# A change to a kernel

A Trainium2 kernel in Tile. Each change is traced through the code before it is run; then its result is given, and at the end why.

## The kernel

This version passes the check below. Lines that stand in the diff are not repeated here, as marked.

~~~python
import math
from contextlib import ExitStack
import concourse.bass as bass
import concourse.tile as tile
from concourse import mybir
from concourse.masks import make_identity
from concourse._compat import with_exitstack
F32 = mybir.dt.float32
BF16 = mybir.dt.bfloat16
I32 = mybir.dt.int32
AF = mybir.ActivationFunctionType
ALU = mybir.AluOpType
AX = mybir.AxisListType
PSUM = bass.MemoryType.PSUM
EPS = 1e-5
Q = 127.0
MAGIC = 12582912.0
RSQRT_SEED = float(0x5F3759DF)
@with_exitstack
def xattn_ffn_kernel(
    ctx: ExitStack,
    tc: tile.TileContext,
    x: bass.AP,
    cT: bass.AP,
    wq: bass.AP,
    wk: bass.AP,
    wv: bass.AP,
    wo: bass.AP,
    gq: bass.AP,
    gk: bass.AP,
    w1T: bass.AP,
    b1: bass.AP,
    w2T: bass.AP,
    b2: bass.AP,
    out: bass.AP,
):
    nc = tc.nc
    P = 128
    B, S, C = x.shape
    CC, SK = cT.shape[1:]
    INNER = wq.shape[1]
# ... lines 42 to 61 stand in the diff
    def mm_tile(name):
# ... lines 63 to 83 stand in the diff
        j = small.tile([P, 16], I32, tag="rs_j", name="rs_j")[:rows, :n]
        t = small.tile([P, 16], F32, tag="rs_t", name="rs_t")[:rows, :n]
        u = small.tile([P, 16], F32, tag="rs_u", name="rs_u")[:rows, :n]
        nc.vector.tensor_scalar(a, ss, scale, EPS, ALU.mult, ALU.add)
        nc.vector.tensor_single_scalar(i, a.bitcast(I32), 1, ALU.logical_shift_right)
        nc.vector.tensor_scalar(j, i, -1.0, RSQRT_SEED, ALU.mult, ALU.add)
        g = j.bitcast(F32)
        for _ in range(3):
            nc.vector.scalar_tensor_tensor(t, g, -0.5, g, ALU.mult, ALU.mult)
            nc.vector.tensor_tensor(u, t, a, ALU.mult)
            nc.vector.scalar_tensor_tensor(y, u, 1.5, g, ALU.add, ALU.mult)
            g = y
    def layernorm_stats(src, mv):
# ... lines 97 to 126 stand in the diff
            in_=srcT[i * n_k * P : (i + 1) * n_k * P, :].rearrange("(k p) n -> p k n", p=P),
        )
        return st
    def weight_absmax(srcT, width, i, pm, absmax, tag):
        st = weight_piece(srcT, width, i, f"{tag}_max")
        nc.vector.tensor_reduce(pm[:, i : i + 1], st, AX.X, ALU.max, apply_absolute_value=True)
        if i == NP - 1:
            pm1 = small.tile([P, 1], F32, tag="pm1", name=f"pm1_{tag}")
            nc.vector.tensor_reduce(pm1, pm, AX.X, ALU.max)
# ... lines 136 to 142 stand in the diff
        (w1T, F, absw1, w1q.rearrange("p k n -> p (k n)"), "w1"),
        (w2T, C, absw2, w2q.rearrange("p k n -> p (k n)"), "w2"),
    ):
        pm = const.tile([P, NP], F32, name=f"pm_{tag}")
        for i in range(NP):
# ... lines 148 to 454 stand in the diff
    from concourse.bass_utils import run_bass_kernel_spmd
    given = {
        "x": inputs["x"],
        "ctxT": np.asarray(inputs["ctx_1024"]).transpose(0, 2, 1),
        "wq": inputs["L0_xattn_Wq"],
        "wk": inputs["L0_xattn_Wk"],
        "wv": inputs["L0_xattn_Wv"],
        "wo": inputs["L0_xattn_Wo"],
        "gq": inputs["L0_xattn_gq"],
        "gk": inputs["L0_xattn_gk"],
        "w1T": np.asarray(inputs["L0_ffn_W1"]).T,
        "b1": inputs["L0_ffn_B1"],
        "w2T": np.asarray(inputs["L0_ffn_W2"]).T,
        "b2": inputs["L0_ffn_B2"],
    }
    nc = bacc.Bacc("TRN2", target_bir_lowering=False, num_devices=1)
    arrays, args = {}, []
    for name, a in given.items():
        a = np.ascontiguousarray(a)
        arrays[f"in_{name}"] = a
        args.append(nc.dram_tensor(f"in_{name}", a.shape, mybir.dt.from_np(a.dtype), kind="ExternalInput").ap())
    shape = np.shape(inputs["x"])
    args.append(nc.dram_tensor("out_0", shape, F32, kind="ExternalOutput").ap())
    with tile.TileContext(nc) as tc:
        xattn_ffn_kernel(tc, *args)
    r = run_bass_kernel_spmd(nc, [arrays], core_ids=[0])
    return r.results[0]["out_0"]
~~~

## The check

Each version is built for the chip and then run in the instruction-level simulator with its race detector on. The run must end, and the outputs must be finite and agree with the reference within bounds. A version can fail by a data race, a semaphore race, a deadlock, NaN or inf, wrong values, a read of memory that it has not written, or a refusal by the build. The simulator fills memory that was never written with NaN and refuses most reads of bytes that still belong to an earlier tile. Tile gives a tile its slot at its first write; tiles of one tag take their slots in the order in which the code first writes them, while other ready work may be reordered; a deadlock over slots is found when the kernel is built.

## Change 1, to the kernel above

~~~diff
--- before.py
+++ after.py
@@ -42,20 +42,22 @@
     D = gq.shape[0]
     F = w1T.shape[1]
     KC, KCC, KF = C // P, CC // P, F // P
-    HG = 2
+    HG = 4
     NG = INNER // (HG * D)
     GW = HG * D
     NJ = 3
     SJ = SK // NJ
-    T = B * S
-    TH = T // 2
-    BH = B // 2
     BP = 2
+    NPAIR = B // BP
+    TP = BP * S
     NW = 512
     PIECE = 2048
     NP = KC * F // PIECE
     const = ctx.enter_context(tc.tile_pool(name="const", bufs=1))
-    small = ctx.enter_context(tc.tile_pool(name="small", bufs=4))
+    small = ctx.enter_context(tc.tile_pool(name="small", bufs=3))
+    wpool = ctx.enter_context(tc.tile_pool(name="wpool", bufs=1))
+    work = ctx.enter_context(tc.tile_pool(name="work", bufs=2))
+    ffn = ctx.enter_context(tc.tile_pool(name="ffn", bufs=1))
     ps_mm = ctx.enter_context(tc.tile_pool(name="ps_mm", bufs=3, space=PSUM))
     ps_tr = ctx.enter_context(tc.tile_pool(name="ps_tr", bufs=2, space=PSUM))
     ps_sc = ctx.enter_context(tc.tile_pool(name="ps_sc", bufs=3, space=PSUM))
@@ -63,21 +65,24 @@
         return ps_mm.tile([P, NW], F32, tag="mm", name=name)
     def tr_tile(name):
         return ps_tr.tile([P, NW], F32, tag="tr", name=name)
+    def trh_tile(name):
+        return ps_tr.tile([P, 2 * NW], BF16, tag="tr", name=name)
     ident = const.tile([P, P], F32, name="ident")
     make_identity(nc, ident)
+    ident_h = const.tile([P, P], BF16, name="ident_h")
+    nc.vector.tensor_copy(ident_h, ident)
     ones = const.tile([P, 1], F32, name="ones")
     nc.vector.memset(ones, 1.0)
     neg_magic = const.tile([P, 1], F32, name="neg_magic")
     nc.vector.memset(neg_magic, -MAGIC)
-    cT_sb = const.tile([P, B, KCC, SK], F32, name="cT_sb")
-    c_sb = const.tile([SJ, B, NJ, CC], F32, name="c_sb")
-    aT = const.tile([P, KC, T], F32, name="aT")
     gq_sb = const.tile([D, 1], F32, name="gq_sb")
     gk_sb = const.tile([D, 1], F32, name="gk_sb")
     w1q = const.tile([P, KC, F], BF16, name="w1q")
     w2q = const.tile([P, KF, C], BF16, name="w2q")
     absw1 = const.tile([P, 1], F32, name="absw1")
     absw2 = const.tile([P, 1], F32, name="absw2")
+    b1_sb = const.tile([S, F], F32, name="b1_sb")
+    b2_sb = const.tile([S, C], F32, name="b2_sb")
     def rsqrt(y, ss, rows, n, scale):
         a = small.tile([P, 16], F32, tag="rs_a", name="rs_a")[:rows, :n]
         i = small.tile([P, 16], I32, tag="rs_i", name="rs_i")[:rows, :n]
@@ -97,30 +102,40 @@
         st = small.tile([S, 6], F32, tag="bn", name="bn")
         nc.vector.bn_stats(out=st, in_=src)
         nc.vector.bn_aggr(out=mv, in_=st)
-    def quantize(t, src, absmax, rows):
+    def quant_scale(absmax, rows):
         s = small.tile([P, 1], F32, tag="qs", name="qs")[:rows]
         nc.vector.reciprocal(s, absmax)
         nc.vector.tensor_scalar(s, s, Q, None, ALU.mult)
-        nc.vector.tensor_scalar(t, src, s, MAGIC, ALU.mult, ALU.add)
-        nc.vector.tensor_scalar(t, t, MAGIC + Q, MAGIC - Q, ALU.min, ALU.max)
-    attn_pools = ExitStack()
-    wpool = attn_pools.enter_context(tc.tile_pool(name="wpool", bufs=2))
-    work = attn_pools.enter_context(tc.tile_pool(name="work", bufs=2))
-    stage = attn_pools.enter_context(tc.tile_pool(name="stage", bufs=1))
-    xnT = work.tile([P, KC, T], F32, name="xnT", bufs=1)
-    def load_group(g):
-        cols = bass.ts(g, GW)
+        return s
+    def load_wq(g):
         wq_t = wpool.tile([P, KC, GW], F32, tag="wq", name=f"wq_{g}")
-        wk_t = wpool.tile([P, KCC, GW], F32, tag="wk", name=f"wk_{g}")
+        nc.sync.dma_start(
+            out=wq_t, in_=wq[:, bass.ts(g % NG, GW)].rearrange("(k p) n -> p k n", p=P)
+        )
+        return wq_t
+    def load_wk(g):
+        wk_t = wpool.tile([P, KCC, GW], F32, tag="wk", name=f"wk_{g}", bufs=2)
+        nc.sync.dma_start(
+            out=wk_t, in_=wk[:, bass.ts(g % NG, GW)].rearrange("(k p) n -> p k n", p=P)
+        )
+        return wk_t
+    def load_wvo(g):
+        cols = bass.ts(g % NG, GW)
         wv_t = wpool.tile([P, KCC, GW], F32, tag="wv", name=f"wv_{g}")
         wo_t = wpool.tile([P, HG, C], F32, tag="wo", name=f"wo_{g}")
-        nc.sync.dma_start(out=wq_t, in_=wq[:, cols].rearrange("(k p) n -> p k n", p=P))
-        nc.sync.dma_start(out=wk_t, in_=wk[:, cols].rearrange("(k p) n -> p k n", p=P))
         nc.sync.dma_start(out=wv_t, in_=wv[:, cols].rearrange("(k p) n -> p k n", p=P))
         nc.sync.dma_start(out=wo_t, in_=wo[cols, :].rearrange("(h p) c -> p h c", p=P))
-        return wq_t, wk_t, wv_t, wo_t
+        return wv_t, wo_t
+    def load_ctx(b):
+        t = work.tile([P, KCC, SK], F32, tag="cT", name=f"cT_{b}", bufs=3)
+        nc.sync.dma_start(out=t, in_=cT[b].rearrange("(k p) s -> p k s", p=P))
+        return t
+    def load_x(p, tag):
+        t = work.tile([S, BP, C], F32, tag=tag, name=f"{tag}_{p}", bufs=1)
+        nc.sync.dma_start(out=t, in_=x[p * BP : (p + 1) * BP].rearrange("b s c -> s b c"))
+        return t
     def weight_piece(srcT, width, i, tag):
-        st = stage.tile([P, PIECE], F32, tag="stage", name=f"stage_{tag}_{i}")
+        st = ffn.tile([P, PIECE], F32, tag="hid", name=f"stage_{tag}_{i}")
         n_k = PIECE // width
         nc.sync.dma_start(
             out=st.rearrange("p (k n) -> p k n", n=width),
@@ -136,7 +151,8 @@
             nc.gpsimd.partition_all_reduce(absmax, pm1, P, bass.bass_isa.ReduceOp.max)
     def weight_quantize(srcT, width, i, absmax, dst, tag):
         st = weight_piece(srcT, width, i, f"{tag}_q")
-        quantize(st, st, absmax, P)
+        nc.vector.tensor_scalar(st, st, quant_scale(absmax, P), MAGIC, ALU.mult, ALU.add)
+        nc.vector.tensor_scalar(st, st, MAGIC + Q, MAGIC - Q, ALU.min, ALU.max)
         nc.scalar.activation(dst[:, bass.ts(i, PIECE)], st, AF.Identity, bias=neg_magic)
     weight_jobs = []
     for srcT, width, absmax, dst, tag in (
@@ -148,307 +164,342 @@
             weight_jobs.append(lambda a=(srcT, width, i, pm, absmax, tag): weight_absmax(*a))
         for i in range(NP):
             weight_jobs.append(lambda a=(srcT, width, i, absmax, dst, tag): weight_quantize(*a))
-    def first_layernorm(x_t, b0):
-        n = x_t.shape[1]
-        mv = small.tile([S, n, 2], F32, tag="mv", name=f"mv_{b0}")
-        for i in range(n):
+    def first_layernorm(p, x_t):
+        mv = small.tile([S, BP, 2], F32, tag="mv", name=f"mv_{p}")
+        for i in range(BP):
             layernorm_stats(x_t[:, i, :], mv[:, i, :])
-        rstd = small.tile([S, n], F32, tag="rstd", name=f"rstd_{b0}")
-        rsqrt(rstd, mv[:, :, 1], S, n, 1.0)
-        for i in range(n):
-            b = b0 + i
-            xi = x_t[:, i, :]
-            nc.vector.tensor_scalar(xi, xi, mv[:, i, 0:1], rstd[:, i : i + 1], ALU.subtract, ALU.mult)
-            pt = tr_tile(f"pxn_{b}")
+        rstd = small.tile([S, BP], F32, tag="rstd", name=f"rstd_{p}")
+        rsqrt(rstd, mv[:, :, 1], S, BP, 1.0)
+        xnT = work.tile([P, KC, TP], F32, tag="xnT", name=f"xnT_{p}")
+        for i in range(BP):
+            xn = ffn.tile([S, C], F32, tag="xn", name=f"xn_{p}_{i}")
+            nc.vector.tensor_scalar(
+                xn, x_t[:, i, :], mv[:, i, 0:1], rstd[:, i : i + 1], ALU.subtract, ALU.mult
+            )
+            pt = tr_tile(f"pxn_{p}_{i}")
             for k in range(KC):
-                nc.tensor.transpose(pt[:, k * S : (k + 1) * S], xi[:, k * P : (k + 1) * P], ident[:S, :S])
+                nc.tensor.transpose(pt[:, k * S : (k + 1) * S], xn[:, k * P : (k + 1) * P], ident[:S, :S])
             nc.scalar.copy(
-                xnT[:, :, b * S : (b + 1) * S], pt[:, : KC * S].rearrange("p (k s) -> p k s", s=S)
-            )
-    def context_rows(b):
+                xnT[:, :, i * S : (i + 1) * S], pt[:, : KC * S].rearrange("p (k s) -> p k s", s=S)
+            )
+        return xnT
+    def context_rows(b, cT_t):
+        c_t = work.tile([SJ, NJ, CC], F32, tag="c", name=f"c_{b}", bufs=3)
         for j0, j1 in ((0, 2), (2, 3)):
             pt = tr_tile(f"pc_{b}_{j0}")
             for j in range(j0, j1):
                 for k in range(KCC):
                     nc.tensor.transpose(
                         pt[:SJ, (j - j0) * CC + k * P : (j - j0) * CC + (k + 1) * P],
-                        cT_sb[:, b, k, j * SJ : (j + 1) * SJ], ident,
+                        cT_t[:, k, j * SJ : (j + 1) * SJ], ident,
                     )
             nc.scalar.copy(
-                c_sb[:, b, j0:j1, :].rearrange("p j c -> p (j c)"), pt[:SJ, : (j1 - j0) * CC]
-            )
-    def queries(g, half, wq_t):
-        qT = work.tile([D, HG, TH], F32, tag="qT", name=f"qT_{g}_{half}", bufs=3)
-        pss = ps_sc.tile([P, NW], F32, tag="sc", name=f"pss_{g}_{half}")
-        for h in range(HG):
-            pq = mm_tile(f"pq_{g}_{half}_{h}")
-            for k in range(KC):
-                nc.tensor.matmul(
-                    pq[:, :TH], wq_t[:, k, h * D : (h + 1) * D], xnT[:, k, bass.ts(half, TH)],
-                    start=(k == 0), stop=(k == KC - 1),
-                )
-            sq = work.tile([D, TH], F32, tag="qsq", name=f"qsq_{g}_{half}_{h}")
-            nc.scalar.activation(sq, pq[:, :TH], AF.Square)
-            nc.vector.tensor_scalar(qT[:, h, :], pq[:, :TH], gq_sb, None, ALU.mult)
-            for bb in range(BH):
-                col = bb * HG + h
-                nc.tensor.matmul(
-                    pss[:S, col : col + 1], sq[:, bb * S : (bb + 1) * S], ones, start=True, stop=True
-                )
-        rq = work.tile([S, BH * HG], F32, tag="rq", name=f"rq_{g}_{half}", bufs=3)
-        rsqrt(rq, pss[:S, : BH * HG], S, BH * HG, 1.0 / D)
+                c_t[:, j0:j1, :].rearrange("p j c -> p (j c)"), pt[:SJ, : (j1 - j0) * CC]
+            )
+        return c_t
+    def queries(G, wq_t, xnT):
+        qT = work.tile([D, HG, TP], F32, tag="qT", name=f"qT_{G}")
+        pss = ps_sc.tile([P, NW], F32, tag="sc", name=f"pss_{G}")
+        for h0 in range(0, HG, 2):
+            pq = mm_tile(f"pq_{G}_{h0}")
+            for h in range(h0, h0 + 2):
+                for k in range(KC):
+                    nc.tensor.matmul(
+                        pq[:, (h - h0) * TP : (h - h0 + 1) * TP], wq_t[:, k, h * D : (h + 1) * D],
+                        xnT[:, k, :], start=(k == 0), stop=(k == KC - 1),
+                    )
+            sq = work.tile([D, 2, TP], F32, tag="qsq", name=f"qsq_{G}_{h0}", bufs=1)
+            nc.scalar.activation(sq.rearrange("p h t -> p (h t)"), pq[:, : 2 * TP], AF.Square)
+            nc.vector.tensor_scalar(
+                qT[:, h0 : h0 + 2, :].rearrange("p h t -> p (h t)"), pq[:, : 2 * TP], gq_sb, None, ALU.mult
+            )
+            for h in range(h0, h0 + 2):
+                for i in range(BP):
+                    col = i * HG + h
+                    nc.tensor.matmul(
+                        pss[:S, col : col + 1], sq[:, h - h0, i * S : (i + 1) * S], ones,
+                        start=True, stop=True,
+                    )
+        rq = work.tile([S, BP * HG], F32, tag="rq", name=f"rq_{G}")
+        rsqrt(rq, pss[:S, : BP * HG], S, BP * HG, 1.0 / D)
         nc.vector.tensor_scalar(rq, rq, 1.0 / math.sqrt(D), None, ALU.mult)
         return qT, rq
-    def keys(g, b, wk_t):
-        kk = work.tile([SJ, NJ, GW], F32, tag="kk", name=f"kk_{g}_{b}", bufs=3)
-        for j0, j1 in ((0, 2), (2, 3)):
-            pk = mm_tile(f"pkk_{g}_{b}_{j0}")
-            for j in range(j0, j1):
-                for k in range(KCC):
-                    nc.tensor.matmul(
-                        pk[:SJ, (j - j0) * GW : (j - j0 + 1) * GW],
-                        cT_sb[:, b, k, j * SJ : (j + 1) * SJ], wk_t[:, k, :],
-                        start=(k == 0), stop=(k == KCC - 1),
-                    )
-            nc.scalar.copy(kk[:, j0:j1, :].rearrange("p j n -> p (j n)"), pk[:SJ, : (j1 - j0) * GW])
-        sq = work.tile([SJ, NJ, GW], F32, tag="ksq", name=f"ksq_{g}_{b}", bufs=1)
-        nc.gpsimd.tensor_tensor(sq, kk, kk, ALU.mult)
-        ss = small.tile([SJ, NJ * HG], F32, tag="kss", name=f"kss_{g}_{b}")
-        nc.vector.tensor_reduce(ss, sq.rearrange("p j (h d) -> p (j h) d", d=D), AX.X, ALU.add)
-        rk = small.tile([SJ, NJ * HG], F32, tag="rk", name=f"rk_{g}_{b}")
-        rsqrt(rk, ss, SJ, NJ * HG, 1.0 / D)
-        kv = kk.rearrange("p j (h d) -> p (j h) d", d=D)
-        nc.vector.tensor_tensor(kv, kv, rk.unsqueeze(2).to_broadcast([SJ, NJ * HG, D]), ALU.mult)
+    def keys(u, cT_t, wk_t):
+        kk = work.tile([SJ, NJ, GW], F32, tag="kk", name=f"kk_{u}")
+        ss = small.tile([SJ, NJ, HG], F32, tag="kss", name=f"kss_{u}")
+        for j in range(NJ):
+            pk = mm_tile(f"pkk_{u}_{j}")
+            for k in range(KCC):
+                nc.tensor.matmul(
+                    pk[:SJ, :GW], cT_t[:, k, j * SJ : (j + 1) * SJ], wk_t[:, k, :],
+                    start=(k == 0), stop=(k == KCC - 1),
+                )
+            nc.scalar.copy(kk[:, j, :], pk[:SJ, :GW])
+            sq = work.tile([SJ, GW], F32, tag="ksq", name=f"ksq_{u}_{j}")
+            nc.gpsimd.tensor_tensor(sq, kk[:, j, :], kk[:, j, :], ALU.mult)
+            nc.vector.tensor_reduce(ss[:, j, :], sq.rearrange("p (h d) -> p h d", d=D), AX.X, ALU.add)
+        rk = small.tile([SJ, NJ, HG], F32, tag="rk", name=f"rk_{u}")
+        rsqrt(rk.rearrange("p j h -> p (j h)"), ss.rearrange("p j h -> p (j h)"), SJ, NJ * HG, 1.0 / D)
+        for j in range(NJ):
+            kv = kk[:, j, :].rearrange("p (h d) -> p h d", d=D)
+            nc.vector.tensor_tensor(kv, kv, rk[:, j, :].unsqueeze(2).to_broadcast([SJ, HG, D]), ALU.mult)
         return kk
-    def keys_T(g, b, kk):
-        kT = work.tile([D, HG, SK], F32, tag="kT", name=f"kT_{g}_{b}")
+    def keys_T(u, kk):
+        kT = work.tile([D, HG, SK], F32, tag="kT", name=f"kT_{u}")
         for h in range(HG):
-            pk = tr_tile(f"pk_{g}_{b}_{h}")
+            pk = tr_tile(f"pk_{u}_{h}")
             for j in range(NJ):
                 nc.tensor.transpose(
                     pk[:, j * SJ : (j + 1) * SJ], kk[:, j, h * D : (h + 1) * D], ident[:SJ, :SJ]
                 )
-            nc.scalar.activation(kT[:, h, :], pk[:, :SK], AF.Copy, scale=gk_sb)
+            if h % 2:
+                nc.vector.tensor_scalar(kT[:, h, :], pk[:, :SK], gk_sb, None, ALU.mult)
+            else:
+                nc.scalar.activation(kT[:, h, :], pk[:, :SK], AF.Copy, scale=gk_sb)
         return kT
-    def attention_probs(g, b, qT, rq, kT):
+    def attention_probs(u, qT, rq, kT):
         probs = []
-        bb = b % BH
+        i = u % BP
         for h in range(HG):
-            sc = ps_sc.tile([P, NW], F32, tag="sc", name=f"sc_{g}_{b}_{h}")
+            sc = ps_sc.tile([P, NW], F32, tag="sc", name=f"sc_{u}_{h}")
             nc.tensor.matmul(
-                sc[:S, :SK], qT[:, h, bb * S : (bb + 1) * S], kT[:, h, :], start=True, stop=True
-            )
-            scale = rq[:, bb * HG + h : bb * HG + h + 1]
-            top = small.tile([S, 1], F32, tag="top", name=f"top_{g}_{b}_{h}")
+                sc[:S, :SK], qT[:, h, i * S : (i + 1) * S], kT[:, h, :], start=True, stop=True
+            )
+            scale = rq[:, i * HG + h : i * HG + h + 1]
+            top = small.tile([S, 1], F32, tag="top", name=f"top_{u}_{h}", bufs=4)
             nc.vector.tensor_reduce(top, sc[:S, :SK], AX.X, ALU.max, negate=True)
-            bias = small.tile([S, 1], F32, tag="bias", name=f"bias_{g}_{b}_{h}")
+            bias = small.tile([S, 1], F32, tag="bias", name=f"bias_{u}_{h}", bufs=4)
             nc.vector.tensor_tensor(bias, top, scale, ALU.mult)
-            p = work.tile([S, SK], F32, tag="p", name=f"p_{g}_{b}_{h}", bufs=3)
-            total = small.tile([S, 1], F32, tag="total", name=f"total_{g}_{b}_{h}")
+            p = work.tile([S, SK], F32, tag="p", name=f"p_{u}_{h}", bufs=5)
+            total = small.tile([S, 1], F32, tag="total", name=f"total_{u}_{h}", bufs=4)
             nc.scalar.activation(p, sc[:S, :SK], AF.Exp, bias=bias, scale=scale, accum_out=total)
-            inv = small.tile([S, 1], F32, tag="inv", name=f"inv_{g}_{b}_{h}")
+            inv = small.tile([S, 1], F32, tag="inv", name=f"inv_{u}_{h}", bufs=4)
             nc.vector.reciprocal(inv, total)
             nc.vector.tensor_scalar(p, p, inv, None, ALU.mult)
             probs.append(p)
         return probs
-    def probs_T(g, b, probs):
-        pT = work.tile([SJ, NJ, HG, S], F32, tag="pT", name=f"pT_{g}_{b}")
+    def probs_T(u, probs):
+        pT = work.tile([SJ, NJ, HG, S], F32, tag="pT", name=f"pT_{u}")
         for h in range(HG):
-            pp = tr_tile(f"pp_{g}_{b}_{h}")
+            pp = tr_tile(f"pp_{u}_{h}")
             for j in range(NJ):
                 nc.tensor.transpose(
                     pp[:SJ, j * S : (j + 1) * S], probs[h][:, j * SJ : (j + 1) * SJ], ident[:S, :S]
                 )
             src = pp[:SJ, : NJ * S].rearrange("p (j s) -> p j s", s=S)
             if h % 2:
+                nc.vector.tensor_copy(pT[:, :, h, :], src)
+            else:
                 nc.scalar.copy(pT[:, :, h, :], src)
-            else:
-                nc.vector.tensor_copy(pT[:, :, h, :], src)
         return pT
     weighed = {}
-    def weigh_context(g, b, pT):
-        pair = b // BP
-        if b % BP == 0:
-            weighed[g, pair] = work.tile(
-                [P, KCC, HG, BP, S], F32, tag="wc", name=f"wc_{g}_{pair}", bufs=3
-            )
-        pu = mm_tile(f"pu_{g}_{b}")
+    def weigh_context(u, c_t, pT):
+        G, i = divmod(u, BP)
+        if i == 0:
+            weighed[G] = work.tile([P, KCC, HG, BP, S], F32, tag="wc", name=f"wc_{G}", bufs=1)
         for k in range(KCC):
+            pu = mm_tile(f"pu_{u}_{k}")
             for j in range(NJ):
                 nc.tensor.matmul(
-                    pu[:, k * HG * S : (k + 1) * HG * S], c_sb[:, b, j, k * P : (k + 1) * P],
+                    pu[:, : HG * S], c_t[:, j, k * P : (k + 1) * P],
                     pT[:, j, :, :].rearrange("p h s -> p (h s)"),
                     start=(j == 0), stop=(j == NJ - 1),
                 )
-        nc.scalar.copy(
-            weighed[g, pair][:, :, :, b % BP, :].rearrange("p k h s -> p (k h) s"),
-            pu[:, : KCC * HG * S].rearrange("p (n s) -> p n s", s=S),
-        )
-    def values(g, half, wv_t):
-        oT = work.tile([D, HG, TH], F32, tag="oT", name=f"oT_{g}_{half}")
-        pairs = [weighed.pop((g, q)) for q in range(half * BH // BP, (half + 1) * BH // BP)]
-        for h in range(HG):
-            po = mm_tile(f"po_{g}_{half}_{h}")
-            for i, wc in enumerate(pairs):
+            nc.scalar.copy(
+                weighed[G][:, k, :, i, :], pu[:, : HG * S].rearrange("p (h s) -> p h s", s=S)
+            )
+    def values(G, wv_t):
+        oT = work.tile([D, HG, TP], F32, tag="oT", name=f"oT_{G}", bufs=1)
+        wc = weighed.pop(G)
+        for h0 in range(0, HG, 2):
+            po = mm_tile(f"po_{G}_{h0}")
+            for h in range(h0, h0 + 2):
                 for k in range(KCC):
                     nc.tensor.matmul(
-                        po[:, i * BP * S : (i + 1) * BP * S], wv_t[:, k, h * D : (h + 1) * D],
+                        po[:, (h - h0) * TP : (h - h0 + 1) * TP], wv_t[:, k, h * D : (h + 1) * D],
                         wc[:, k, h, :, :].rearrange("p b s -> p (b s)"),
                         start=(k == 0), stop=(k == KCC - 1),
                     )
-            nc.scalar.copy(oT[:, h, :], po[:, :TH])
+            nc.scalar.copy(oT[:, h0 : h0 + 2, :].rearrange("p h t -> p (h t)"), po[:, : 2 * TP])
         return oT
-    def project_out(g, half, oT, wo_t):
-        for c in range(KC):
-            pw = mm_tile(f"pw_{g}_{half}_{c}")
-            for h in range(HG):
-                nc.tensor.matmul(
-                    pw[:, :TH], wo_t[:, h, c * P : (c + 1) * P], oT[:, h, :],
-                    start=(h == 0), stop=(h == HG - 1),
-                )
-            dst = aT[:, c, bass.ts(half, TH)]
+    aTs = {}
+    def project_out(G, oT, wo_t):
+        p, g = divmod(G, NG)
+        if g == 0:
+            aTs[p] = work.tile([P, KC, TP], F32, tag="aT", name=f"aT_{p}", bufs=1)
+        for c0 in range(0, KC, 2):
+            pw = mm_tile(f"pw_{G}_{c0}")
+            for c in range(c0, c0 + 2):
+                for h in range(HG):
+                    nc.tensor.matmul(
+                        pw[:, (c - c0) * TP : (c - c0 + 1) * TP], wo_t[:, h, c * P : (c + 1) * P],
+                        oT[:, h, :], start=(h == 0), stop=(h == HG - 1),
+                    )
+            dst = aTs[p][:, c0 : c0 + 2, :].rearrange("p c t -> p (c t)")
             if g == 0:
-                nc.vector.tensor_copy(dst, pw[:, :TH])
+                nc.vector.tensor_copy(dst, pw[:, : 2 * TP])
             else:
-                nc.vector.tensor_tensor(dst, dst, pw[:, :TH], ALU.add)
-    def load_x(half):
-        st = stage.tile([P, PIECE], F32, tag="stage", name=f"stage_x_{half}")
-        x_t = st[:S, :].rearrange("s (b c) -> s b c", c=C)
-        for b in range(0, BH, 2):
-            b0 = half * BH + b
-            nc.sync.dma_start(out=x_t[:, b : b + 2, :], in_=x[b0 : b0 + 2].rearrange("b s c -> s b c"))
-        return x_t
-    def load_ctx(b):
-        nc.sync.dma_start(out=cT_sb[:, b, :, :], in_=cT[b].rearrange("(k p) s -> p k s", p=P))
-    x_t = load_x(0)
-    groups = {0: load_group(0)}
-    nc.sync.dma_start(out=gq_sb, in_=gq.rearrange("(d o) -> d o", o=1))
-    nc.sync.dma_start(out=gk_sb, in_=gk.rearrange("(d o) -> d o", o=1))
-    for b in range(3):
-        load_ctx(b)
-    for b in range(0, BH, 2):
-        first_layernorm(x_t[:, b : b + 2, :], b)
-    x_t = load_x(1)
-    for b in range(3, B):
-        load_ctx(b)
-    queried = {}
-    NU = NG * B
-    kks, kTs, pTs = {}, {}, {}
-    def make_k(u):
-        if u < NU:
-            g, b = divmod(u, B)
-            kks[u] = keys(g, b, groups[g][1])
-    def make_kT(u):
-        if u < NU:
-            kTs[u] = keys_T(*divmod(u, B), kks.pop(u))
-    make_k(0)
-    queried[0, 0] = queries(0, 0, groups[0][0])
-    make_kT(0)
-    make_k(1)
-    context_rows(0)
-    for u in range(NU + 1):
-        g, b = divmod(u, B)
-        done = None
-        if u < NU:
-            if b == 0 and g + 1 < NG:
-                groups[g + 1] = load_group(g + 1)
-            probs = attention_probs(g, b, *queried[g, b // BH], kTs.pop(u))
-        if u > 0:
-            gd, bd = divmod(u - 1, B)
-            weigh_context(gd, bd, pTs.pop(u - 1))
-            if bd % BH == BH - 1:
-                done = gd, bd // BH
-        make_k(u + 2)
-        if done is not None:
-            oT = values(*done, groups[done[0]][2])
-        if u < NU:
-            pTs[u] = probs_T(g, b, probs)
-        if done is not None:
-            project_out(*done, oT, groups[done[0]][3])
-        if u == 0:
-            for i in range(0, BH, 2):
-                first_layernorm(x_t[:, i : i + 2, :], BH + i)
-        if u + 1 < B:
-            context_rows(u + 1)
-        if u == 1:
-            queried[0, 1] = queries(0, 1, groups[0][0])
-        if g + 1 < NG and b in (2, 5):
-            half = (2, 5).index(b)
-            queried[g + 1, half] = queries(g + 1, half, groups[g + 1][0])
-        make_kT(u + 1)
-        if u >= B and weight_jobs and u % 2 == 0:
-            weight_jobs.pop(0)()
-    attn_pools.close()
-    ffn = ctx.enter_context(tc.tile_pool(name="ffn", bufs=2))
-    b1_sb = ffn.tile([S, F], F32, name="b1_sb", bufs=1)
-    b2_sb = ffn.tile([S, C], F32, name="b2_sb", bufs=1)
-    nc.sync.dma_start(out=b1_sb, in_=b1.partition_broadcast(S))
-    nc.sync.dma_start(out=b2_sb, in_=b2.partition_broadcast(S))
-    x2 = ffn.tile([S, B, C], F32, name="x2", bufs=1)
-    for b in range(0, B, 2):
-        nc.sync.dma_start(out=x2[:, b : b + 2, :], in_=x[b : b + 2].rearrange("b s c -> s b c"))
+                nc.vector.tensor_tensor(dst, dst, pw[:, : 2 * TP], ALU.add)
     def row_absmax(src, name):
         m = small.tile([S, 1], F32, tag="rowmax", name=name)
         nc.vector.tensor_reduce(m, src, AX.X, ALU.max, apply_absolute_value=True)
         return m
     def dequant_scale(m, absw, name):
-        d = small.tile([S, 1], F32, tag="deq", name=name)
+        d = small.tile([S, 1], F32, tag="deq", name=name, bufs=4)
         nc.vector.tensor_scalar(d, m, absw[:S], 1.0 / (Q * Q), ALU.mult, ALU.mult)
         return d
-    def quantized_T(t, n, tag, name):
-        dst = ffn.tile([P, n, S], BF16, tag=tag, name=name)
-        for k0 in range(0, n, 4):
-            pt = tr_tile(f"{name}_{k0}")
-            for k in range(4):
+    def quantize_rows(dst, t, absmax):
+        nc.vector.tensor_scalar(t, t, quant_scale(absmax, S), MAGIC, ALU.mult, ALU.add)
+        nc.vector.tensor_scalar(dst, t, MAGIC, Q, ALU.subtract, ALU.min)
+    def transpose_rows(dst, src, n, name):
+        step = min(n, 8)
+        for k0 in range(0, n, step):
+            pt = trh_tile(f"{name}_{k0}")
+            for k in range(step):
                 nc.tensor.transpose(
-                    pt[:, k * S : (k + 1) * S], t[:, (k0 + k) * P : (k0 + k + 1) * P], ident[:S, :S]
+                    pt[:, k * S : (k + 1) * S], src[:, (k0 + k) * P : (k0 + k + 1) * P], ident_h[:S, :S]
                 )
-            nc.scalar.activation(
-                dst[:, k0 : k0 + 4, :].rearrange("p k s -> p (k s)"), pt[:, : 4 * S],
-                AF.Identity, bias=neg_magic,
-            )
-        return dst
-    def ffn_in(b):
-        pa = ps_sc.tile([P, NW], F32, tag="sc", name=f"pa_{b}")
-        for c in range(KC):
-            nc.tensor.transpose(pa[:S, c * P : (c + 1) * P], aT[:, c, b * S : (b + 1) * S], ident)
-        nc.vector.tensor_tensor(x2[:, b, :], x2[:, b, :], pa[:S, :C], ALU.add)
-        mv = small.tile([S, 2], F32, tag="mv2", name=f"mv2_{b}")
-        layernorm_stats(x2[:, b, :], mv)
-        rstd = small.tile([S, 1], F32, tag="rstd2", name=f"rstd2_{b}")
-        rsqrt(rstd, mv[:, 1:2], S, 1, 1.0)
-        xn = ffn.tile([S, C], F32, tag="xn2", name=f"xn2_{b}")
-        nc.vector.tensor_scalar(xn, x2[:, b, :], mv[:, 0:1], rstd, ALU.subtract, ALU.mult)
-        m = row_absmax(xn, f"m1_{b}")
-        quantize(xn, xn, m, S)
-        return quantized_T(xn, KC, "xqT", f"xqT_{b}"), dequant_scale(m, absw1, f"d1_{b}")
-    def ffn_rest(b, xqT, d1):
-        hid = ffn.tile([S, F], F32, tag="hid", name=f"hid_{b}")
-        for n in range(F // NW):
-            cols = bass.ts(n, NW)
-            ph = mm_tile(f"ph_{b}_{n}")
-            for k in range(KC):
-                nc.tensor.matmul(ph[:S, :], xqT[:, k, :], w1q[:, k, cols], start=(k == 0), stop=(k == KC - 1))
-            pre = ffn.tile([S, NW], F32, tag="pre", name=f"pre_{b}_{n}", bufs=3)
-            nc.vector.scalar_tensor_tensor(pre, ph[:S, :], d1, b1_sb[:, cols], ALU.mult, ALU.add)
-            nc.scalar.activation(hid[:, cols], pre, AF.Gelu_apprx_tanh)
-        m = row_absmax(hid, f"m2_{b}")
-        quantize(hid, hid, m, S)
-        hqT = quantized_T(hid, KF, "hqT", f"hqT_{b}")
-        d2 = dequant_scale(m, absw2, f"d2_{b}")
-        py = ps_sc.tile([P, NW], F32, tag="sc", name=f"py_{b}")
-        for k in range(KF):
-            nc.tensor.matmul(py[:S, :C], hqT[:, k, :], w2q[:, k, :], start=(k == 0), stop=(k == KF - 1))
-        y = ffn.tile([S, C], F32, tag="y", name=f"y_{b}")
-        nc.vector.scalar_tensor_tensor(y, py[:S, :C], d2, b2_sb, ALU.mult, ALU.add)
-        nc.gpsimd.tensor_tensor(y, y, x2[:, b, :], ALU.add)
-        nc.sync.dma_start(out=out[b], in_=y)
-    nxt = ffn_in(0)
-    for b in range(B):
-        cur = nxt
-        if b + 1 < B:
-            nxt = ffn_in(b + 1)
-        ffn_rest(b, *cur)
+            nc.vector.tensor_copy(
+                dst[:, k0 : k0 + step, :].rearrange("p k s -> p (k s)"), pt[:, : step * S]
+            )
+    def ffn_steps(p, x2):
+        mv = small.tile([S, BP, 2], F32, tag="mv2", name=f"mv2_{p}", bufs=2)
+        rstd = small.tile([S, BP], F32, tag="rstd2", name=f"rstd2_{p}", bufs=2)
+        st = {}
+        def residual():
+            for i in range(BP):
+                pa = tr_tile(f"pa_{p}_{i}")
+                for c in range(KC):
+                    nc.tensor.transpose(
+                        pa[:S, c * P : (c + 1) * P], aTs[p][:, c, i * S : (i + 1) * S], ident
+                    )
+                nc.vector.tensor_tensor(x2[:, i, :], x2[:, i, :], pa[:S, :C], ALU.add)
+                layernorm_stats(x2[:, i, :], mv[:, i, :])
+            rsqrt(rstd, mv[:, :, 1], S, BP, 1.0)
+        def first(i):
+            xn = ffn.tile([S, C], F32, tag="xn", name=f"xn2_{p}_{i}")
+            nc.vector.tensor_scalar(
+                xn, x2[:, i, :], mv[:, i, 0:1], rstd[:, i : i + 1], ALU.subtract, ALU.mult
+            )
+            m = row_absmax(xn, f"m1_{p}_{i}")
+            d1 = dequant_scale(m, absw1, f"d1_{p}_{i}")
+            xq = ffn.tile([S, C], BF16, tag="xq", name=f"xq_{p}_{i}")
+            quantize_rows(xq, xn, m)
+            xqT = ffn.tile([P, KC, S], BF16, tag="xqT", name=f"xqT_{p}_{i}")
+            transpose_rows(xqT, xq, KC, f"pxq_{p}_{i}")
+            hid = ffn.tile([P, PIECE], F32, tag="hid", name=f"hid_{p}_{i}")[:S, :]
+            for n in range(F // NW):
+                cols = bass.ts(n, NW)
+                ph = mm_tile(f"ph_{p}_{i}_{n}")
+                for k in range(KC):
+                    nc.tensor.matmul(
+                        ph[:S, :], xqT[:, k, :], w1q[:, k, cols], start=(k == 0), stop=(k == KC - 1)
+                    )
+                nc.vector.scalar_tensor_tensor(
+                    hid[:, cols], ph[:S, :], d1, b1_sb[:, cols], ALU.mult, ALU.add
+                )
+            nc.scalar.activation(hid, hid, AF.Gelu_apprx_tanh)
+            st["hid"] = hid
+        def middle(i):
+            hid = st.pop("hid")
+            m = row_absmax(hid, f"m2_{p}_{i}")
+            st["d2"] = dequant_scale(m, absw2, f"d2_{p}_{i}")
+            hq = ffn.tile([S, F], BF16, tag="hq", name=f"hq_{p}_{i}")
+            quantize_rows(hq, hid, m)
+            st["hq"] = hq
+        def last(i):
+            hqT = ffn.tile([P, KF, S], BF16, tag="hqT", name=f"hqT_{p}_{i}")
+            transpose_rows(hqT, st.pop("hq"), KF, f"phq_{p}_{i}")
+            py = mm_tile(f"py_{p}_{i}")
+            for k in range(KF):
+                nc.tensor.matmul(py[:S, :C], hqT[:, k, :], w2q[:, k, :], start=(k == 0), stop=(k == KF - 1))
+            y = ffn.tile([S, C], F32, tag="y", name=f"y_{p}_{i}")
+            nc.vector.scalar_tensor_tensor(y, py[:S, :C], st.pop("d2"), b2_sb, ALU.mult, ALU.add)
+            nc.gpsimd.tensor_tensor(y, y, x2[:, i, :], ALU.add)
+            nc.sync.dma_start(out=out[p * BP + i], in_=y)
+        steps = [residual]
+        for i in range(BP):
+            steps += [lambda i=i: first(i), lambda i=i: middle(i), lambda i=i: last(i)]
+        return steps
+    NGG = NPAIR * NG
+    NU = NGG * BP
+    cTs, cs, kks, kTs, pTs, queried = {}, {}, {}, {}, {}, {}
+    wqs, wks, wvos, xs, xnTs = {}, {}, {}, {}, {}
+    def batch_of(u):
+        return u // (NG * BP) * BP + u % BP
+    def make_k(u):
+        if u < NU:
+            kks[u] = keys(u, cTs[batch_of(u)], wks[u // BP])
+    def make_kT(u):
+        if u < NU:
+            kTs[u] = keys_T(u, kks.pop(u))
+    xs[0] = load_x(0, "x1")
+    wqs[0] = load_wq(0)
+    wks[0] = load_wk(0)
+    cTs[0] = load_ctx(0)
+    nc.sync.dma_start(out=gq_sb, in_=gq.rearrange("(d o) -> d o", o=1))
+    nc.sync.dma_start(out=gk_sb, in_=gk.rearrange("(d o) -> d o", o=1))
+    cTs[1] = load_ctx(1)
+    wks[1] = load_wk(1)
+    wvos[0] = load_wvo(0)
+    xnTs[0] = first_layernorm(0, xs[0])
+    queried[0] = queries(0, wqs.pop(0), xnTs[0])
+    wqs[1] = load_wq(1)
+    make_k(0)
+    make_kT(0)
+    make_k(1)
+    cs[0] = context_rows(0, cTs[0])
+    cs[1] = context_rows(1, cTs[1])
+    nc.sync.dma_start(out=b1_sb, in_=b1.partition_broadcast(S))
+    nc.sync.dma_start(out=b2_sb, in_=b2.partition_broadcast(S))
+    steps = []
+    for u in range(NU + 1):
+        G, i = divmod(u, BP)
+        p, g = divmod(G, NG)
+        ends = i == 0 and u > 0
+        if u < NU:
+            probs = attention_probs(u, *queried[G], kTs.pop(u))
+        if u > 0:
+            weigh_context(u - 1, cs[batch_of(u - 1)], pTs.pop(u - 1))
+        if i == BP - 1 and G + 1 < NGG:
+            queried[G + 1] = queries(G + 1, wqs.pop(G + 1), xnTs[(G + 1) // NG])
+            if G + 2 < NGG:
+                wqs[G + 2] = load_wq(G + 2)
+        make_k(u + 2)
+        if i == BP - 1 and G + 2 < NGG:
+            wks[G + 2] = load_wk(G + 2)
+        if ends:
+            oT = values(G - 1, wvos[G - 1][0])
+        if u < NU:
+            pTs[u] = probs_T(u, probs)
+        if ends:
+            project_out(G - 1, oT, wvos.pop(G - 1)[1])
+            if G < NGG:
+                wvos[G] = load_wvo(G)
+            if G % NG == 0:
+                steps = ffn_steps(G // NG - 1, load_x(G // NG - 1, "x2"))
+        elif steps:
+            steps.pop(0)()
+        if u < NU and p + 1 < NPAIR:
+            if (g, i) == (1, 0):
+                xs[p + 1] = load_x(p + 1, "x1")
+                cTs[(p + 1) * BP] = load_ctx((p + 1) * BP)
+            if (g, i) == (2, 0):
+                xnTs[p + 1] = first_layernorm(p + 1, xs[p + 1])
+            if (g, i) == (2, 1):
+                cs[(p + 1) * BP] = context_rows((p + 1) * BP, cTs[(p + 1) * BP])
+            if (g, i) == (3, 0):
+                cTs[(p + 1) * BP + 1] = load_ctx((p + 1) * BP + 1)
+        if u < NU and p > 0 and (g, i) == (0, 1):
+            cs[p * BP + 1] = context_rows(p * BP + 1, cTs[p * BP + 1])
+        if ends and steps and g > 0:
+            steps.pop(0)()
+        make_kT(u + 1)
+        for _ in range(2 if u > 0 else 0):
+            if weight_jobs and u < NG * BP + 2:
+                weight_jobs.pop(0)()
+    for step in steps:
+        step()
 def kernel(**inputs):
     import numpy as np
     import concourse.bacc as bacc
~~~

### Trace

1. Hunks in order.
 - Constants: HG 2→4, so GW doubles and NG halves; T/TH/BH give way to NPAIR and TP. `small` goes to 3 bufs; wpool (1), work (2) and ffn (1) now live for the whole kernel.
 - `trh_tile`: BF16 tile in tag `tr`. New `ident_h`; `b1_sb`/`b2_sb` move to const; `cT_sb`, `c_sb`, `aT` become rotating tags.
 - `quantize` is split into `quant_scale` and `quantize_rows`; weight staging uses ffn tag `hid`.
 - Loaders are split per weight; queries, keys, probabilities, weigh, values and projection are re-indexed by unit u and group G.
 - The FFN becomes a list of seven steps per pair, interleaved with attention. The main loop is new.

2. Shapes. `setup_inputs` is not printed, so sizes come from the passing code. `pk[:SJ, : (j1 - j0) * GW]` in one 512-wide bank fits GW=256, D=128, new GW=512. The old x stage holds BH·C in 2048, consistent with C=512, B=8; `hid` viewed as [P, PIECE] and sliced by F needs F=2048. CC=256 gives KCC=2. TH=4S≤512 gives S≤128, so 2·TP≤512 holds. NP=4 means 16 weight jobs. The old loop ran them at even u from 8 to 8·NG, which is 4·NG−3 jobs, so old NG≥5. INNER=2048 gives new NG=4, the value that `(g, i) == (3, 0)` needs. INNER itself is not visible.

3. Does every PSUM write fit one bank? `pk[:SJ, :GW]` is 512 fp32; `pq`, `po`, `pw` reach 2·TP≤512; `pu` reaches HG·S≤512. `trh_tile` is 1024 bf16, 2 KiB, and step·S≤8·128. Pools take 3+2+3=8 banks. Two heads share the `pq` bank, but head h finishes all k before h+1 opens. The Trainium skill says first_mm clears bits, not data, so the first head's finished sums stay. The same holds for `pss`, whose columns `i * HG + h` run 0..7, exactly the `BP * HG` that `rsqrt` reads.

4. Is the BF16 transpose legal? Source `xq`, identity `ident_h` and output are all BF16. The Trainium skill states that transposes write the input dtype uncast, two 2-byte slots per aligned word. Runs of S elements start at k·S; S even keeps every word paired, and S is 128 by the tiling. VectorE may read bf16 PSUM. `ident_h` is copied from `ident` after `make_identity`.

5. Does quantization keep its values? `t` is stored as fp32 after adding MAGIC, which rounds it. Then `MAGIC, Q, ALU.subtract, ALU.min` gives integers. The lower clamp is gone, but |src|·Q/absmax is at most 127 plus a rounding error far below 0.5, so −127 is the floor. Integers up to 127 are exact in BF16. Weights keep both clamps and `neg_magic`.

6. SBUF, taking S=128 and the upper limit SK=384. const: w1q 16384, w2q 16384, b1 8192, b2 2048, identities 768, about 44 KiB. small: about 3 KiB. wpool: 8192+2·4096+4096+8192=28672. work: cT 9216, c 9216, x1 and x2 8192, xnT 8192, qT 8192, qsq 2048, kk 12288, ksq 4096, kT 12288, p 7680, pT 12288, wc 8192, oT 4096, aT 4096, about 108 KiB. ffn: 8192+2048+1024+1024+4096+4096+2048=22528. That is about 205 KiB against about 208, so the limit is near if SK=384.
 Can SK be 384? The old kernel at S=128, SK=384 needs about 214400 bytes before `small`, above about 212,800, so it would not have been built. At S=128, SK is therefore smaller. Each column of SK costs 3·8+2·16+5·4=76 bytes now against 8·8+2·8+3·4=92 then, plus 4·CC terms that are fixed. Space closes.

7. Trips: prologue, u=0. `keys(0)` needs `cTs[0]`, `wks[0]`: loaded. `queries(0)` pops `wqs[0]`, and `load_wq(1)` comes after its readers. kk (2 bufs): kk0 is consumed by `make_kT(0)`, kk1 is live, `make_k(2)` reuses kk0's slot. `make_kT(1)` ends the trip. kT alternates likewise.

8. u=1 (G=0, i=1). `weigh_context(0)` opens wc_0. `queries(1)` pops `wqs[1]`, then load 2. `make_k(3)` uses `wks[1]`; `load_wk(2)` takes the slot of `wks[0]`, last read by units 0 and 1 in the prologue. At u=2: weigh unit 1, `values(0)` pops wc_0, `project_out(0)` uses wo, and only then `load_wvo(1)`. wc_1 opens at u=3, after wc_0's last reader. The single buffers hold.

9. Crossing to pair 1. cT has 3 bufs: cT2 at u=2, cT3 at u=6 in cT0's slot. cT0's last keys are unit 6, made at u=4. `make_k(8)` at u=6 finds cT2; `make_k(9)` at u=7 finds cT3. c: cs2 at u=5; cs3 at u=9 replaces cs0, last weighed at u=7 (unit 6); cs3's first use is u=10. xnT_1 is made at u=4 and read by `queries(4)` at u=7. Middle trip u=14: cT5 replaces cT2, whose last keys, unit 14, were issued at u=12. Could x1 be overwritten early? x1_1 loads at u=2, after `first_layernorm(0)`. No slot waits on a later reader.

10. FFN interleaving. At u=8 `project_out(3)` completes aT_0 and `steps` is built with x2_0. u=9 runs residual through `elif steps`; u=10 runs first(0) at the `g > 0` line; u=11 middle, u=12 last, u=13..15 the second row. Seven steps, seven trips, so u=16 overwrites an empty list. aT has one buffer: aT_1's first write is in `project_out(4)` at u=10; aT_0's last read is residual at u=9. x2_1 loads at u=16, after last(1) at u=15. This was the place most likely to cycle, and the order is right by one trip.

11. Tag `hid` is shared by weight staging and activations. Jobs run two per trip from u=1, so 16 end at u=8, before first(0) at u=10; each job uses its stage tile only inside itself. `hid` passes from first(i) to middle(i) with no other `hid` allocation between. Tag `xn` at u=12 is used by `first_layernorm(2)` while that trip's step is last(0), which does not use it. absw1, absw2, w1q and w2q are written before their readers.

12. Last trip, u=32: G=16, no attention, weigh 31, `values(15)`, `project_out(15)`, steps for pair 3, run after the loop. Guards `G < NGG`, `u < NU` and `p + 1 < NPAIR` stop the overruns.

13. Small tags: top/bias/total/inv have 4 bufs for 4 heads; p has 5 for 4 held; `deq` has 4 for at most two live. Operands: gpsimd touches only SBUF. VectorE instructions have at most one PSUM tensor input.

14. Weighing: no failure was followed to its end. Residual risks are unseen sizes (INNER, SK) and the one-buffer tags. The riskiest new access is aT_1 over aT_0, closed by the residual step running at u=9, before `if g == 0` reallocates at u=10. The forecast is a pass.

Verdict before the run: it passes the check (chance of passing: 83 in 100).

### Result

The version passed the check. It also gave the right result on a Trainium2 chip.

## Why change 1 passed

A near version deadlocked:

~~~text
DeadlockException: Deadlock detected!
Tile x2_2_2579 (needed by I-2580, InstDMACopy from kernel.py::135) is waiting for a slot of tag 'x2' of pool 'work' (bufs=2); all of that tag's slots are held by x2_0_100, x2_1_851.
Tile wq_8_3238 (needed by I-3239, InstDMACopy from kernel.py::112) is waiting for a slot of tag 'wq' of pool 'wpool' (bufs=1); all of that tag's slots are held by wq_7_2761.
Tile wk_9_3735 (needed by I-3736, InstDMACopy from kernel.py::118) is waiting for a slot of tag 'wk' of pool 'wpool' (bufs=2); all of that tag's slots are held by wk_7_2807, wk_8_3284.
[cut]
~~~

From that version to this one:

~~~diff
--- before.py
+++ after.py
@@ -131,6 +131,6 @@
         nc.sync.dma_start(out=t, in_=cT[b].rearrange("(k p) s -> p k s", p=P))
         return t
-    def load_x(p):
-        t = work.tile([S, BP, C], F32, tag="x2", name=f"x2_{p}")
+    def load_x(p, tag):
+        t = work.tile([S, BP, C], F32, tag=tag, name=f"{tag}_{p}", bufs=1)
         nc.sync.dma_start(out=t, in_=x[p * BP : (p + 1) * BP].rearrange("b s c -> s b c"))
         return t
@@ -434,5 +434,5 @@
         if u < NU:
             kTs[u] = keys_T(u, kks.pop(u))
-    xs[0] = load_x(0)
+    xs[0] = load_x(0, "x1")
     wqs[0] = load_wq(0)
     wks[0] = load_wk(0)
@@ -478,10 +478,10 @@
                 wvos[G] = load_wvo(G)
             if G % NG == 0:
-                steps = ffn_steps(G // NG - 1, xs[G // NG - 1])
+                steps = ffn_steps(G // NG - 1, load_x(G // NG - 1, "x2"))
         elif steps:
             steps.pop(0)()
         if u < NU and p + 1 < NPAIR:
             if (g, i) == (1, 0):
-                xs[p + 1] = load_x(p + 1)
+                xs[p + 1] = load_x(p + 1, "x1")
                 cTs[(p + 1) * BP] = load_ctx((p + 1) * BP)
             if (g, i) == (2, 0):
~~~

The easiest place to break is the life of the x tile. Its first reader is `first_layernorm`; its last is `last(1)`, fifteen trips after the first attention unit of that pair starts (u=0 to u=15 for pair 0).

The near version used one tag, bufs=2, and handed `xs[G // NG - 1]` to `ffn_steps`. x2_0 stays held until `last(1)` at u=15. x2_2 is first written at u=10, with x2_0 and x2_1 holding both slots: the message's first line.

Waiting from u=10 to u=15 would be only a delay unless u=15 needs x2_2. Likely it does: `first_layernorm(2)` at u=12 reads x2_2 and writes the one-buffer tag `xn`, which `first(1)` at u=13 takes next. So x2_2 → `xn` → `first(1)` → `last(1)` → release of x2_0 → x2_2. The cut message does not name that link; wq_8 and wk_9 are likely queued behind it.

Here `load_x(G // NG - 1, "x2")` fetches x again. x1_2 at u=10 needs only `first_layernorm(1)`, done at u=4; x2_1 loads at u=16, after `last(1)` at u=15. The rule, first write in code order with a slot needing its holder's release, comes from the check's text and the message. The near version built no program.

The trace in hindsight. The forecast was right. Step 10 decided it: "x2_1 loads at u=16, after last(1) at u=15", with step 9 covering x1. Step 11 noted that `xn` is shared at u=12, but did not follow the order from `first_layernorm(2)` to `first(1)` at u=13, the likely link in the near version. Step 14 named aT riskiest; x was the tile that failed next door.

Steps 2, 4 and 6 rest on unprinted shapes; "S is 128 by the tiling" is a guess, since the code shows only upper bounds. The successful build settles the space doubt and the slot order of the one-buffer tags; the right result on the chip was run separately.

To carry over. When a Tile change interleaves two phases, for each tile that both phases read compare the trip of the next same-tag load that finds all of that tag's slots held with the trip of the holder's last read, and check whether that last read depends on the load, directly or through another shared tag.
